# Two gated cross-attention and mixture-of-experts blocks over batched latents

A Trainium2 kernel in Tile, and a series of changes to it. Each change is traced through the code, then its result is given.

The kernel keeps eight batches of 100 latents in the `xs` tiles and updates them in place. The first attention either projects and attends to all 722 context rows (`attend_to_all`) or, when the mask leaves few rows, gathers them two batches at a time (`attend_to_few`), interleaving matmul steps from the list `fill` with the softmax; both add a normalised output projection to `xs`. A router then picks two experts a token, `dispatch` computes on VectorE which slot and row each token takes, and `Mixture` gathers rows, runs the expert matmuls through PSUM and scatters gated results with accumulating indirect DMAs. A second attention and a second mixture follow. Tile derives every semaphore from the accesses to tiles, and tiles of one tag share that tag's `bufs` slots.

## The inputs

The reference program's inputs, by name, type and shape:

~~~text
x: float32 [8, 100, 512]
ctx_1024: float32 [8, 722, 512]
mask_BxS2_bk0: bool [8, 722]
g_xattn: float32 [2]
g_ffn: float32 [2]
L0_xattn_ln_x_g: float32 [512]
L0_xattn_ln_x_b: float32 [512]
L0_xattn_ln_l_g: float32 [512]
L0_xattn_ln_l_b: float32 [512]
L0_xattn_Wq: float32 [512, 1024]
L0_xattn_Wkv: float32 [512, 2048]
L0_xattn_Wout: float32 [1024, 512]
L0_xattn_ln_o_g: float32 [512]
L0_xattn_ln_o_b: float32 [512]
L0_ffn_router_w: float32 [512, 4]
L0_ffn_router_b: float32 [4]
L0_ffn_w1: float32 [4, 512, 2048]
L0_ffn_w3: float32 [4, 512, 2048]
L0_ffn_w2: float32 [4, 2048, 512]
L1_xattn_Wq: float32 [512, 512]
L1_xattn_bq: float32 [512]
L1_xattn_Wk: float32 [512, 512]
L1_xattn_bk: float32 [512]
L1_xattn_Wv: float32 [512, 512]
L1_xattn_bv: float32 [512]
L1_xattn_Wo: float32 [512, 512]
L1_xattn_bo: float32 [512]
L1_ffn_Wg: float32 [8, 512]
L1_ffn_W1: float32 [8, 1024, 512]
L1_ffn_W2: float32 [8, 1024, 512]
L1_ffn_W3: float32 [8, 512, 1024]
~~~

## The kernel

This version passes the check below. Parts that the changes do not touch are left out, as marked.

~~~python
from contextlib import ExitStack
import concourse.bass as bass
import concourse.tile as tile
from concourse import mybir
from concourse._compat import with_exitstack
from concourse.masks import make_identity
FP = mybir.dt.float32
BF = mybir.dt.bfloat16
U8 = mybir.dt.uint8
I32 = mybir.dt.int32
AF = mybir.ActivationFunctionType
ALU = mybir.AluOpType
AX = mybir.AxisListType
PSUM = bass.MemoryType.PSUM
P = 128
B = 8
S = 100
D = 512
KC = D // P
NT = B * S
HALF = NT // 2
CTX = 722
KEYS = CTX + S
KH = KEYS // 2
# ... lines 25 to 27 left out
STRIDE = 16
M1 = CTX // STRIDE
E0, F0 = 4, 2048
E1, F1 = 8, 1024
FG = 512
EPS = 1e-5
BIG = 1e30
FEW = P
FK = S + FEW
PAIRS = B // 2
WHOLE = 2 * P
EARLY0, EARLY1 = 6, 5
SLOTS0 = (2, 0, 4, (2 * NT - WHOLE + E0 * (WHOLE - 1)) // WHOLE, 192)
SLOTS1 = (2, 4, 3, (2 * NT - 2 * EARLY1 * S // E1 + E1 * (WHOLE - 1)) // WHOLE, 160)
LEAD = 2 * P
FMAX = 3.4028234663852886e38
CT = [(t * P, min(P, CTX - t * P)) for t in range((CTX + P - 1) // P)]
KT_ = [(t * P, min(P, KEYS - t * P)) for t in range((KEYS + P - 1) // P)]
NKT = len(KT_)
V_XG, V_XB, V_LG, V_LB, V_BQ, V_BK, V_BV = range(7)
R_OG, R_OB, R_BO = range(3)
# ... lines 49 to 76 left out
):
    nc = tc.nc
    const = ctx.enter_context(tc.tile_pool(name="const", bufs=1))
    state = ctx.enter_context(tc.tile_pool(name="state", bufs=1))
    small = ctx.enter_context(tc.tile_pool(name="small", bufs=4))
    dram = ctx.enter_context(tc.tile_pool(name="dram", bufs=1, space=bass.MemoryType.DRAM))
    ident = const.tile([P, P], FP, name="ident")
    make_identity(nc, ident)
    neg_half = const.tile([P, 8], FP, name="neg_half")
    nc.gpsimd.memset(neg_half, -0.5)
    keep = ctx.enter_context(tc.tile_pool(name="keep", bufs=1))
    k1T = keep.tile([P, H1 // 4, B * M1], FP, name="k1T")
    v1T = keep.tile([P, H1 // 4, B * M1], FP, name="v1T")
    lg0 = state.tile([S, B, E0], FP, name="lg0")
    outp = tc.alloc_tile_pool(name="a_out", bufs=1, side="right")
    wpool = tc.alloc_tile_pool(name="a_w", bufs=1)
    prep = tc.alloc_tile_pool(name="p_w", bufs=1, side="right")
    m8 = prep.tile([PAIRS, 2 * CTX], U8, name="m8")
    nc.sync.dma_start(m8, mask.rearrange("(i j) t -> i (j t)", j=2))
    xs = [state.tile([S, D], FP, tag=f"x{b}", name=f"x{b}") for b in range(B)]
    def load_x(*bs):
        for b in bs:
            nc.sync.dma_start(xs[b], x[b])
    load_x(0, 1)
    vp = const.tile([P, 7, KC], FP, name="vp")
    nc.sync.dma_start(vp, vecs_p)
    gt = const.tile([P, 4], FP, name="gt")
# ... lines 104 to 107 left out
    wq = wpool.tile([P, KC, IN0], FP, name="wq")
    wo = outp.tile([P, IN0 // P, D], FP, name="wo")
    oT0 = outp.tile([P, IN0 // P, 2 * S], FP, name="oT0")
# ... lines 111 to 114 left out
    def row(i, name, pool=const):
        t = pool.tile([S, D], FP, name=name)
        return t, lambda: nc.sync.dma_start(t, vecs_r[i].partition_broadcast(S))
    og, load_og = row(R_OG, "og", outp)
    ob, load_ob = row(R_OB, "ob", outp)
    bo, load_bo = row(R_BO, "bo")
    rb = const.tile([S, E0], FP, name="rb")
    rw = const.tile([P, KC, E0], FP, name="rw")
    wg = const.tile([P, KC, E1], FP, name="wg")
    wkv_r = wkv0.rearrange("(kc p) n -> p kc n", p=P)
    def load_kv0(pool, tag, i, bufs=1):
        t = pool.tile([P, KC, 512], FP, tag=tag, name="wkv", bufs=bufs)
        nc.sync.dma_start(t, wkv_r[:, :, bass.ts(i, 512)])
        return t
    def load_rest():
        nc.sync.dma_start(wo, wo0.rearrange("(c p) n -> p c n", p=P))
        load_x(*range(4, B))
        load_og()
        load_ob()
        load_bo()
        nc.sync.dma_start(rb, router_b.partition_broadcast(S))
        nc.sync.dma_start(rw, router_w.rearrange("(kc p) e -> p kc e", p=P))
        nc.sync.dma_start(wg, f1_wg.rearrange("(kc p) e -> p kc e", p=P))
        load_blank()
    def fold_gates():
        for v in (og, ob):
            nc.gpsimd.tensor_scalar(v, v, t_attn[0][:S], None, ALU.mult)
        nc.gpsimd.tensor_scalar(bo, bo, t_attn[1][:S], None, ALU.mult)
    ones = const.tile([P, P], FP, name="ones")
    nc.gpsimd.memset(ones, 1.0)
    below = const.tile([P, P], FP, name="below")
# ... lines 146 to 149 left out
    lanes = const.tile([P, WHOLE], FP, name="lanes")
# ... lines 151 to 154 left out
    tokens = const.tile([P, 2 * B], FP, name="tokens")
# ... lines 156 to 159 left out
    nothing = const.tile([1, 512], BF, name="nothing")
    nc.vector.memset(nothing, 0.0)
    zeros = const.tile([P, E1], FP, name="zeros")
    nc.vector.memset(zeros, 0.0)
    spare = const.tile([P, 2 * P // 4], FP, name="spare")
# ... lines 165 to 168 left out
    xnd = dram.tile([LEAD + NT, D], FP, name="xnd")
    xr = dram.tile([LEAD + NT, D], FP, name="xr")
    blank = const.tile([P, P], FP, name="blank")
# ... lines 172 to 178 left out
    def token_rows(b):
        return bass.ds(LEAD + b * S, S)
    ranks = {}
    for e in (E0, E1):
        r = const.tile([P, B, e], FP, name=f"rank{e}")
# ... lines 184 to 186 left out
    again = const.tile([P, E1, B], FP, name="again")
    nc.gpsimd.memset(again, 1.0)
    nc.gpsimd.memset(again[:, :, 0:1], 0.0)
    def stats(src, n, mv, i):
        st = small.tile([P, 6], FP, tag="st", name="st", bufs=8)
# ... lines 192 to 201 left out
    lane = wpool.tile([P, 1], FP, name="lane")
# ... lines 203 to 206 left out
    cum = wpool.tile([PAIRS, 2 * CTX], FP, name="cum")
    cum_d = dram.tile([PAIRS, 2 * CTX], FP, name="cum_d")
    most = wpool.tile([1, 1], I32, name="most")
    with ExitStack() as ph:
        ps_c = ph.enter_context(tc.tile_pool(name="p_ps", bufs=1, space=PSUM))
        nc.vector.tensor_copy(cum, m8)
        nc.vector.tensor_tensor_scan(cum, cum, cum, 0.0, ALU.add, ALU.max)
        pm = ps_c.tile([1, 512], FP, name="pm")
# ... lines 215 to 217 left out
        top = prep.tile([1, 1], FP, name="top")
# ... lines 219 to 222 left out
        wv = [load_kv0(wpool, "wv0", 2)]
        nc.sync.dma_start(cum0, cum_d[0].partition_broadcast(P))
        wv.append(load_kv0(wpool, "wv1", 3))
    prep.release()
    few = nc.values_load(most, min_val=0, max_val=2 * CTX)
    def norm_latents(bs, las):
        for src in ([xs[b] for b in bs], las):
            mv = small.tile([P, 2, 2], FP, tag="mv2", name="mv2", bufs=4)
            for j in range(2):
                stats(src[j], S, mv, j)
            rstd(mv, S, 0, 2)
            for j in range(2):
                normalize(las[j], src[j], mv, S, j)
# ... lines 236 to 239 left out
    def project_parts(b, cuts, ps, tag, work, y_tag="y", y_bufs=1):
        n = IN0 // P
        py = ps.tile([P, 512], FP, tag=tag, name="py")
        for c in range(n):
            if c in cuts:
                yield
            nc.tensor.matmul(
                py[:S], oT0[:, c, bass.ts(b % 2, S)], wo[:, c, :], start=(c == 0), stop=(c == n - 1)
            )
        add_normed(b, py, work, y_tag, y_bufs)
    def project_out(b, *where):
        for _ in project_parts(b, (), *where):
            pass
    def project_pair(bs, ps, tag, work, turned):
        pys = []
        def products(hf):
            pt = ps.tile([P, 512], FP, tag=tag, name="py_w")
            for i in range(2):
                for c in range(IN0 // P):
                    nc.tensor.matmul(
                        pt[:, bass.ts(i, 2 * S)],
                        wo[:, c, bass.ts(2 * hf + i, P)],
                        oT0[:, c, :],
                        start=(c == 0),
                        stop=(c == IN0 // P - 1),
                    )
            yT = work.tile([P, 2, 2 * S], FP, tag=turned, name="yT0")
            nc.scalar.copy(yT.rearrange("p i s -> p (i s)"), pt[:, : 4 * S])
            return yT
        def back(hf, yT):
            for j in range(2):
                if not hf:
                    pys.append(ps.tile([P, 512], FP, tag=tag, name="py"))
                for i in range(2):
                    nc.tensor.transpose(
                        pys[j][:S, bass.ts(2 * hf + i, P)], yT[:, i, bass.ts(j, S)], ident
                    )
        yTs = []
        yield 5.4, lambda: yTs.append(products(0))
        def second():
            yTs.append(products(1))
            back(0, yTs[0])
        yield 5.6, second
        def last():
            back(1, yTs[1])
            for j, b in enumerate(bs):
                add_normed(b, pys[j], work, "y", 1)
        yield 0.5, last
    def add_normed(b, py, work, y_tag, y_bufs):
        mv = small.tile([P, 1, 2], FP, tag="mv", name="mv", bufs=6)
        stats(py[:S], S, mv, 0)
        rstd(mv, S, 0)
        y = work.tile([S, D], FP, tag=y_tag, name=f"y{b}", bufs=y_bufs)
# ... lines 293 to 299 left out
    def norm_rows(b, work, acc, queue):
        mv = small.tile([P, 1, 2], FP, tag="mv", name="mv", bufs=6)
        stats(xs[b], S, mv, 0)
        rstd(mv, S, 0)
        xn = work.tile([S, D], FP, tag="xn", name=f"xn{b}", bufs=1)
# ... lines 305 to 308 left out
    def route(b, ps, tag, work, w, lg, acc, copy, queue, xn=None):
        if xn is None:
            xn = norm_rows(b, work, acc, queue)
        pt = ps.tile([P, 512], FP, tag=tag, name="pt_r")
# ... lines 313 to 316 left out
        xT = work.tile([P, KC * S], FP, tag="xTb", name=f"xTb{b}", bufs=1)
# ... lines 318 to 327 left out
    def over(t, e):
        return t.unsqueeze(2).to_broadcast([*t.shape, e])
# ... lines 330 to 386 left out
    class First:
        def __init__(self, E, early, lg, gates, t_gate):
            self.E, self.early, self.lg, self.gates, self.t_gate = E, early, lg, gates, t_gate
            self.rows = state.tile([P, 2], I32, name=f"f_rows{E}")
            self.gate = state.tile([P, 2], FP, name=f"f_gate{E}")
            self.e = state.tile([1, 1], I32, name=f"f_e{E}")
            self.e_late = state.tile([1, 1], I32, name=f"f_el{E}")
            self.taken = state.tile([P, E], FP, name=f"f_taken{E}")
        def find(self, space, ps, tag):
# ... lines 396 to 402 left out
            def by_token(k):
                return q[:S, k].rearrange("p e b -> p b e")
# ... lines 405 to 409 left out
            pp = ps.tile([P, 512], FP, tag=tag, name="pp_f")
# ... lines 411 to 447 left out
            pe = ps.tile([P, 512], FP, tag=tag, name="pe_f")
# ... lines 449 to 467 left out
    lg1 = state.tile([S, B, E1], FP, name="lg1")
    first0 = First(E0, EARLY0, lg0, gates_0, t_ffn[0])
    first1 = First(E1, EARLY1, lg1, gates_1, t_ffn[1])
    def keys_values_1(chunks, weights, load, ps, tags):
        state_ = {}
        def step(c, kc):
            if (c, kc) == (chunks[0], 0):
                state_["w"] = weights()
            if kc == 0:
                state_["p"] = [ps.tile([P, 512], FP, tag=tag, name="pkv1") for tag in tags]
# ... lines 478 to 493 left out
        for c in chunks:
            for kc in range(KC):
                yield 1.3, lambda c=c, kc=kc: step(c, kc)
    def heads_into(t, c, kc):
        t = t[:, : 4 * B * M1].rearrange("p (r n) -> p r n", r=4)
        nc.sync.dma_start(t, ctx_heads[c, kc])
        return t
    def half_square(t, src, h):
        nc.sync.dma_start(t, src[:, bass.ts(h, D // 2)].rearrange("(c p) n -> p c n", p=P))
        return t
    def load_heads():
        spare_ = wq.rearrange("p k n -> p (k n)").rearrange("p (i n) -> p i n", i=2)
        def load(c, kc):
            if kc < 2:
                t = wv[kc]
                t = t.rearrange("p k n -> p (k n)")
            else:
                t = spare_[:, kc - 2]
            return heads_into(t, c, kc)
        return load
    def load_square(t, src):
        nc.sync.dma_start(t, src.rearrange("(c p) n -> p c n", p=P))
        return t
    def attend_to_all():
        ph = ExitStack()
        ld = ph.enter_context(tc.tile_pool(name="a_ld", bufs=3))
        kvp = ph.enter_context(tc.tile_pool(name="a_kv", bufs=1))
        work = ph.enter_context(tc.tile_pool(name="a_work", bufs=2))
        ps_mm = ph.enter_context(tc.tile_pool(name="a_mm", bufs=3, space=PSUM))
        ps_s = ph.enter_context(tc.tile_pool(name="a_s", bufs=1, space=PSUM))
        ps_t = ph.enter_context(tc.tile_pool(name="a_t", bufs=2, space=PSUM))
        ps_o = ph.enter_context(tc.tile_pool(name="a_o", bufs=1, space=PSUM))
        def prepare(b):
            kvT = kvp.tile([P, KC, KEYS], FP, tag="kvT", name=f"kvT{b}")
            m8 = ld.tile([S, CTX], U8, tag="m8", name=f"m8_{b}", bufs=2)
            nc.sync.dma_start(m8, mask[b].partition_broadcast(S))
            bias = work.tile([S, KEYS], FP, tag="bias", name=f"bias{b}")
            nc.gpsimd.tensor_scalar(bias[:, :CTX], m8, BIG, -BIG, ALU.mult, ALU.add)
            nc.gpsimd.memset(bias[:, CTX:], 0.0)
            for g0 in (0, 4):
# ... lines 534 to 537 left out
                for i, (t0, n) in enumerate(group):
                    ct = ld.tile([P, D], FP, tag="ct", name=f"ct{b}_{g0 + i}", bufs=4)
                    nc.sync.dma_start(ct[:n], ctx_in[b, t0 : t0 + n, :])
                    mv = small.tile([P, 1, 2], FP, tag="mv", name="mv", bufs=6)
# ... lines 542 to 545 left out
                for kc in range(KC):
                    pt = ps_mm.tile([P, 512], FP, tag="mm", name="pt_c")
# ... lines 548 to 560 left out
            la = ld.tile([S, D], FP, tag="la", name=f"la{b}", bufs=1)
            mv = small.tile([P, 1, 2], FP, tag="mv", name="mv", bufs=6)
# ... lines 563 to 565 left out
            mv = small.tile([P, 1, 2], FP, tag="mv", name="mv", bufs=6)
# ... lines 567 to 569 left out
            pt = ps_mm.tile([P, 512], FP, tag="mm", name="pt_l")
# ... lines 571 to 583 left out
            qT = work.tile([P, IN0 // P, S], FP, tag="qT", name=f"qT{b}")
            for g in range(2):
                pq = ps_mm.tile([P, 512], FP, tag="mm", name="pq")
# ... lines 587 to 602 left out
        def project_k(b, kvT, c):
            kT = work.tile([P, KEYS], FP, tag="kT", name=f"kT{b}_{c}", bufs=2)
            for hf in range(2):
                pk = ps_mm.tile([P, 512], FP, tag="mm", name="pk")
# ... lines 607 to 616 left out
        def project_v(b, kvT, hf):
            v = kvp.tile([P, NKT, 512], FP, tag="v", name=f"v{b}_{hf}", bufs=2)
            for t, (k0, n) in enumerate(KT_):
                pv = ps_mm.tile([P, 512], FP, tag="mm", name="pv")
# ... lines 621 to 633 left out
        def softmax(h, qT, kT, bias, sums):
            r = slice((h % 2) * D0, (h % 2) * D0 + D0)
            ps = ps_s.tile([P, 2, 512], FP, tag="s", name="ps_s")
            for hf in range(2):
                nc.tensor.matmul(
                    ps[:S, hf, :KH],
                    qT[r, h // 2, :],
                    kT[r, bass.ts(hf, KH)],
                    start=True,
                    stop=True,
                )
            pr = work.tile([S, KEYS], FP, tag="pr", name="pr", bufs=2)
            nmax = small.tile([S, 1], FP, tag="nmax", name="nmax")
            nc.vector.tensor_tensor_reduce(
                out=pr.rearrange("p (f k) -> p f k", f=2),
                in0=ps[:S, :, :KH],
                in1=bias.rearrange("p (f k) -> p f k", f=2),
                scale=-1.0,
                scalar=FMAX,
                op0=ALU.add,
                op1=ALU.min,
                accum_out=nmax,
            )
            nc.scalar.activation(
                pr, pr, AF.Exp, bias=nmax, scale=-1.0, accum_out=sums[:, h : h + 1]
            )
            return pr
        def weigh(h, pr, v, po):
            prT = work.tile([P, NKT, S], FP, tag="prT", name="prT")
            for t0, t1 in ((0, 4), (4, NKT)):
                pt = ps_t.tile([P, 512], FP, tag="t", name="ps_t")
# ... lines 665 to 687 left out
        def finish_half(b, hf, po, sums, oT):
            rs = small.tile([S, 8], FP, tag="rs", name="rs")
            nc.vector.reciprocal(rs, sums[:, bass.ts(hf, 8)])
            o = work.tile([S, 512], FP, tag="o", name=f"o{b}_{hf}")
# ... lines 692 to 697 left out
            pt = ps_t.tile([P, 512], FP, tag="t", name="ps_ot")
# ... lines 699 to 707 left out
        wk = [load_kv0(kvp, "wk", i, 2) for i in range(2)]
# ... lines 709 to 711 left out
        for b in range(B):
            kvT, bias, qT = ready
            sums = work.tile([S, H0], FP, tag="sums", name=f"sums{b}")
# ... lines 715 to 717 left out
            for hf in range(2):
                po = ps_o.tile([P, 512], FP, tag="o", name=f"po{b}_{hf}")
# ... lines 720 to 739 left out
        space = kvp.tile([P, NKT, 512], FP, tag="v", name="space", bufs=2)
        for _ in first0.find(space.rearrange("p t n -> p (t n)"), ps_mm, "mm"):
            pass
        for _, step in keys_values_1(
            (0, 1),
            lambda: [
                half_square(
                    kvp.tile([P, KC, 512], FP, tag="wk", name="wkv1", bufs=2)[:, :, : D // 2], w, 0
# ... lines 748 to 755 left out
    def attend_to_few():
        ph = ExitStack()
        ld = ph.enter_context(tc.tile_pool(name="f_ld", bufs=2))
        kvp = ph.enter_context(tc.tile_pool(name="f_kv", bufs=2))
        work = ph.enter_context(tc.tile_pool(name="f_work", bufs=2))
        ps_s = ph.enter_context(tc.tile_pool(name="f_s", bufs=1, space=PSUM))
        index = kvp.tile([P, PAIRS], I32, name="index", bufs=1)
        counts = kvp.tile([P, PAIRS, 2], FP, name="counts", bufs=1)
# ... lines 764 to 767 left out
        def find(i, space):
            nc.scalar.copy(
                counts[:, i], space.rearrange("p (b t) -> p b t", b=2)[:, :, CTX - 1]
            )
            at = small.tile([P, 1], FP, tag="at", name="at")
            nc.vector.memset(at, 0.0)
            nc.vector.tensor_scalar(
                space, space, lane, None, ALU.is_le, ALU.add, accum_out=at,
            )
            nc.vector.tensor_scalar(
                index[:, i : i + 1], at, float(2 * CTX - 1), float(i * 2 * CTX),
                ALU.min, ALU.add,
            )
        las = [las0] + [None] * (PAIRS - 1)
        def latents_of(i):
            if i < PAIRS:
                bs = (2 * i, 2 * i + 1)
                las[i] = [
                    ld.tile([S, D], FP, tag=f"la{j}", name=f"la{b}", bufs=1)
# ... lines 787 to 789 left out
        class Pair:
            def __init__(self, i):
# ... lines 792 to 794 left out
                flat = kvp.tile([P, KC * n + FEW], FP, tag="kvT", name=f"kvT{i}", bufs=1)
# ... lines 796 to 800 left out
                self.qT = kvp.tile([P, IN0 // P, 2, S], FP, tag="qT", name=f"qT{i}")
                self.kT = kvp.tile([P, IN0 // P, S + FK], FP, tag="kT", name=f"kT{i}")
                self.v = kvp.tile([P, 3, IN0], FP, tag="v", name=f"v{i}")
            def fetch(self):
                i = self.i
                self.ct = ld.tile([P, D], FP, tag="ct", name=f"ct{i}", bufs=1)
                nc.gpsimd.indirect_dma_start(
                    out=self.ct,
                    out_offset=None,
                    in_=ctx_in.rearrange("b t d -> (b t) d"),
                    in_offset=bass.IndirectOffsetOnAxis(ap=index[:, i : i + 1], axis=0),
                )
# ... lines 813 to 824 left out
            def norm_context(self):
                i = self.i
                mv = small.tile([P, 1, 2], FP, tag="mv", name="mv", bufs=6)
                stats(self.ct, P, mv, 0)
                rstd(mv, P, 0)
                normalize(self.ct, self.ct, mv, P, 0)
                self.bias = []
                for j in range(2):
                    bias = work.tile([S, FK], FP, tag=f"bias{j}", name=f"bias{i}_{j}")
                    lat = bias[:, :S] if j == 0 else bias[:, FEW:]
                    own = bias[:, S:] if j == 0 else bias[:, :FEW]
                    nc.gpsimd.memset(lat, 0.0)
                    nc.gpsimd.tensor_scalar(
                        own, lanes[:S, :FEW], counts[:S, i, j : j + 1], -BIG,
                        ALU.is_ge, ALU.mult,
                    )
                    self.bias.append(bias)
                other = work.tile([S, FEW], FP, tag="cT", name=f"other{i}")
                nc.gpsimd.tensor_scalar(
                    other, lanes[:S, :FEW], counts[:S, i, 0:1], -BIG, ALU.is_lt, ALU.mult,
                )
                nc.gpsimd.tensor_tensor(
                    self.bias[1][:, :FEW], self.bias[1][:, :FEW], other, ALU.add
                )
            def features(self, src, n, k0, g, o):
                pt = ps_mm.tile([P, 512], FP, tag="mm", name="pt_f")
# ... lines 851 to 859 left out
            def latents(self):
                for j in range(2):
                    self.features(las[self.i][j], S, j * FK, V_LG, V_LB)
            def context(self):
                self.features(self.ct, P, S, V_XG, V_XB)
            def queries(self, c0):
                pq = ps_mm.tile([P, 512], FP, tag="mm", name="pq_f")
# ... lines 867 to 880 left out
            def keys(self, c):
                pk = ps_mm.tile([P, 512], FP, tag="mm", name="pk_f")
# ... lines 883 to 891 left out
            def values(self, t, hf):
                k0, n = ((0, S), (S, FEW), (FK, S))[t]
                pv = ps_mm.tile([P, 512], FP, tag="mm", name="pv_f")
# ... lines 895 to 903 left out
        def softmax(p, c):
            ps = ps_s.tile([P, 2, 512], FP, tag="s", name="ps_sf")
            for j in range(2):
                for r in range(2):
                    rows = bass.ts(r, D0)
                    nc.tensor.matmul(
                        ps[:S, r, bass.ts(j, FK)],
                        p.qT[rows, c, j, :],
                        p.kT[rows, c, bass.ds(j * S, FK)],
                        start=True,
                        stop=True,
                    )
            pr = work.tile([S, 2, 2, FK], FP, tag="pr", name="pr_f")
            sm = small.tile([S, 2, 2], FP, tag="smf", name="sm_f")
            for j in range(2):
                for r in range(2):
                    nmax = small.tile([S, 1], FP, tag="nmaxf", name="nmax", bufs=8)
                    nc.vector.tensor_tensor_reduce(
                        out=pr[:, r, j],
                        in0=ps[:S, r, bass.ts(j, FK)],
                        in1=p.bias[j],
                        scale=-1.0,
                        scalar=FMAX,
                        op0=ALU.add,
                        op1=ALU.min,
                        accum_out=nmax,
                    )
                    nc.scalar.activation(
                        pr[:, r, j], pr[:, r, j], AF.Exp, bias=nmax, scale=-1.0,
                        accum_out=sm[:, r, j : j + 1],
                    )
            nc.vector.reciprocal(sm, sm)
            nc.vector.tensor_tensor(
                pr, pr, sm.unsqueeze(3).to_broadcast([S, 2, 2, FK]), ALU.mult
            )
            return c, pr
        def weigh(p, c, pr, po):
            pl = ps_t.tile([P, 512], FP, tag="tl", name="ps_tl")
            pc = ps_t.tile([P, 512], FP, tag="tc", name="ps_tc")
# ... lines 943 to 954 left out
            lT = work.tile([S, 2, 2, S], FP, tag="lT", name="lT")
            nc.vector.tensor_copy(lT.rearrange("p r j s -> p (r j s)"), pl[:S, : 4 * S])
            cT = work.tile([P, 2, 2 * S], FP, tag="cT", name="cT")
# ... lines 958 to 978 left out
        ps_mm = ph.enter_context(tc.tile_pool(name="f_mm", bufs=3, space=PSUM))
        ps_t = ph.enter_context(tc.tile_pool(name="f_t", bufs=1, space=PSUM))
        ps_o = ph.enter_context(tc.tile_pool(name="f_o", bufs=1, space=PSUM))
# ... lines 982 to 984 left out
        wk = [load_kv0(kvp, "wk", i, 2) for i in range(2)]
# ... lines 986 to 994 left out
        kv1 = keys_values_1(
            (0, 1),
            lambda: [
                half_square(
                    kvp.tile([P, KC, 512], FP, tag="wk", name="wkv1")[:, :, : D // 2], w, 0
# ... lines 1000 to 1006 left out
        for i in range(PAIRS):
            fill = before
            following = None
            if i + 1 < PAIRS:
# ... lines 1011 to 1013 left out
                following.fetch()
                following.norm_context()
                steps = list(following.steps())
                steps.insert(9, (0.3, lambda i=i: latents_of(i + 2)))
                fill = fill + steps
            else:
                space = kvp.tile([P, IN0 // P, S + FK], FP, tag="kT", name="space")
                choice = first0.find(space.rearrange("p c n -> p (c n)"), ps_mm, "mm")
                kv = list(kv1)
                c = (0.5, lambda: next(choice, None))
                norms, routes = routes
                fill = fill + norms[:1] + kv[:2] + routes[:1] + norms[1:] + kv[2:3] + routes[1:]
                fill += [c, kv[3], kv[4], c, c, kv[5], c, kv[6], c, kv[7], c]
                routes = ()
            if routes:
                norms, routes = routes
                fill = fill + norms[:1] + routes[:1] + norms[1:] + routes[1:]
            whole = sum(cost for cost, _ in fill)
            done = cost = 0
            last = po = None
            n = IN0 // P
            def finish(c, pr):
                nonlocal po
                if c % 2 == 0:
                    po = ps_o.tile([P, 512], FP, tag="o", name="po_f")
                weigh(pair, c, pr, po)
                if c % 2:
                    nc.scalar.copy(
                        oT0[:, c - 1 : c + 1].rearrange("p c s -> p (c s)"), po[:, : 4 * S]
                    )
            for c in range(n):
                now = softmax(pair, c)
                if following is None and c == n - 1:
                    parts = project_parts(EARLY0, (3, n - 2), ps_mm, "mm", work)
                    fill.insert(-1, (0, lambda: next(parts)))
                while done < len(fill) and (cost < whole * (c + 1) / n or c == n - 1):
                    cost += fill[done][0]
                    fill[done][1]()
                    done += 1
                if last is not None:
                    finish(*last)
                last = now
            if following is None:
                next(parts)
                finish(*last)
                next(parts, None)
                for _ in choice:
                    pass
                break
            finish(*last)
            before = list(project_pair(pair.bs, ps_mm, "mm", work, "cT"))
            rows = {}
            def normed_rows(b, rows=rows):
                rows[b] = norm_rows(b, work, xr, nc.gpsimd)
            def routed(b, rows=rows):
                route(
                    b, ps_mm, "mm", work, rw, lg0, xr, nc.vector.tensor_copy, nc.gpsimd, rows[b]
                )()
            routes = (
                [(0.1, lambda b=b, f=normed_rows: f(b)) for b in pair.bs],
                [(1.5, lambda b=b, f=routed: f(b)) for b in pair.bs],
            )
# ... lines 1076 to 1082 left out
    wts = ctx.enter_context(tc.tile_pool(name="wts", bufs=2))
    kv1 = ctx.enter_context(tc.tile_pool(name="kv1", bufs=1))
    ein = ctx.enter_context(tc.tile_pool(name="ein", bufs=2))
    def weight(tag, src, bufs=2):
        t = wts.tile([P, 4, 512], FP, tag=tag, name=tag, bufs=bufs)
        if len(src.shape) == 3:
            nc.sync.dma_start(t, src.rearrange("o (c p) n -> p (o c) n", p=P))
        else:
            nc.sync.dma_start(t, src.rearrange("(c p) n -> p c n", p=P))
        return t
    def dispatch(E, slots, first, wk_, ps_pool):
        n_mid, n128, _, n256, middle = slots
        base = 2 * n_mid + n128
        n = base + 2 * n256
        v = nc.vector
        m1, s1, m2, s2 = first.gates(
            lambda name, shape: wk_.tile(shape, FP, tag=name, name=name), first.lg
        )
        yield
        s12 = wk_.tile([S, 2, B, E], FP, tag="s12", name="s12")
        v.tensor_copy(s12[:, 0], s1)
        v.tensor_copy(s12[:, 1], s2)
        sel = wk_.tile([S, E, B], FP, tag="sel", name="sel")
        v.tensor_tensor(sel.rearrange("p e b -> p b e"), s1, s2, ALU.add)
        pp = ps_pool.tile([P, 512], FP, tag="m", name="pp")
# ... lines 1108 to 1112 left out
        cnt = wk_.tile([P, 2, E, B], FP, tag="cnt", name="cnt")
        v.tensor_copy(cnt.rearrange("p k e b -> p (k e b)"), pp[:, : 2 * E * B])
        upto = wk_.tile([P, E, B], FP, tag="upto", name="upto")
# ... lines 1116 to 1122 left out
        def vec(name, k=1):
            return wk_.tile([P, k, E], FP, tag=name, name=name)
        def halved(dst, src, bits, name):
            i = wk_.tile(list(src.shape), I32, tag=name, name=name)
# ... lines 1127 to 1132 left out
        halved(q, tot, 8, "q_i")
        left = vec("left")
        v.scalar_tensor_tensor(left, q, -float(WHOLE), tot, ALU.mult, ALU.add)
        some = vec("some")
        v.tensor_scalar(some, left, 0.0, None, ALU.is_gt)
        put = vec("put", 2)
        v.tensor_scalar(put[:, 1], left[:, 0], float(P), None, ALU.is_le)
        v.tensor_tensor(put[:, 1], put[:, 1], some[:, 0], ALU.mult)
        v.tensor_scalar(put[:, 0], left[:, 0], float(middle), None, ALU.is_le)
        v.tensor_tensor(put[:, 0], put[:, 0], some[:, 0], ALU.mult)
        v.tensor_tensor(put[:, 0], put[:, 0], put[:, 1], ALU.subtract)
        ends = vec("ends", 3)
        def running(k, src):
            v.tensor_tensor_scan(ends[:, k], src, zeros[:, :E], 0.0, ALU.add, ALU.add)
        for k, have in ((0, n_mid), (1, n128)):
            running(k, put[:, k])
            fit = vec(f"fit{k}")
            v.tensor_scalar(fit[:, 0], ends[:, k], float(have), None, ALU.is_le)
            v.tensor_tensor(put[:, k], put[:, k], fit[:, 0], ALU.mult)
        apart = vec("apart")
        v.tensor_tensor(apart[:, 0], put[:, 0], put[:, 1], ALU.add)
        yield
        used = vec("used")
        v.tensor_tensor(used, q, some, ALU.add)
        v.tensor_tensor(used, used, apart, ALU.subtract)
        running(2, used[:, 0])
        main = vec("main")
        v.tensor_tensor(main[:, 0], ends[:, 2], used[:, 0], ALU.subtract)
        v.tensor_scalar(main, main, 2.0, float(base), ALU.mult, ALU.add)
        rest = vec("rest_")
        v.tensor_scalar(rest[:, 0], ends[:, 0], 2.0, -2.0, ALU.mult, ALU.add)
        v.tensor_tensor(rest[:, 0], rest[:, 0], put[:, 0], ALU.mult)
        at = vec("at")
        v.scalar_tensor_tensor(
            at[:, 0], ends[:, 1], float(2 * n_mid - 1), put[:, 1], ALU.add, ALU.mult
        )
        v.tensor_tensor(rest, rest, at, ALU.add)
        v.scalar_tensor_tensor(rest, q, -2.0, rest, ALU.mult, ALU.add)
        v.tensor_tensor(rest, rest, main, ALU.subtract)
        v.tensor_tensor(rest, rest, apart, ALU.mult)
        def grid(t):
            return t[:S].to_broadcast([S, B, E])
        yield
        row = wk_.tile([S, B, E], FP, tag="row", name="row")
        v.tensor_tensor(upto[:S], upto[:S], cnt[:S, 0], ALU.subtract)
        v.tensor_tensor(upto[:S], upto[:S], cnt[:S, 1], ALU.add)
        v.tensor_tensor(
            row, upto[:S].rearrange("p e b -> p b e"),
            first.taken[:S].unsqueeze(1).to_broadcast([S, B, E]), ALU.subtract,
        )
        at2 = wk_.tile([S, 2, B, E], FP, tag="at2", name="at2")
        halved(at2[:, 0], row, 7, "row_i")
        v.scalar_tensor_tensor(at2[:, 1], at2[:, 0], -float(P), row, ALU.mult, ALU.add)
        far = wk_.tile([S, B, E], FP, tag="far", name="far")
        v.scalar_tensor_tensor(far, grid(q), 2.0, at2[:, 0], ALU.mult, ALU.is_le)
        v.tensor_tensor(far, far, grid(rest), ALU.mult)
        v.tensor_tensor(far, far, grid(main), ALU.add)
        v.tensor_tensor(at2[:, 0], at2[:, 0], far, ALU.add)
        yield
        hl = wk_.tile([S, 2, 2, B], FP, tag="hl", name="hl")
        for k in range(2):
            t = wk_.tile([S, 2, B, E], FP, tag="pick", name="pick")
            v.tensor_tensor(
                t, s12, at2[:, k].unsqueeze(1).to_broadcast([S, 2, B, E]), ALU.mult
            )
            v.tensor_reduce(hl[:, k], t, AX.X, ALU.add)
        g = wk_.tile([S, 2, B], FP, tag="g", name="g")
        v.tensor_scalar_mul(g[:, 0], m1, first.t_gate[:S])
        v.tensor_scalar_mul(g[:, 1], m2, first.t_gate[:S])
        yield
        def wide(t, n):
            return t.rearrange("p c b -> p (c b)").unsqueeze(2).to_broadcast([S, 2 * B, n])
        of = wk_.tile([S, 2 * B, 2, n], FP, tag="of", name="of")
# ... lines 1206 to 1214 left out
        pe = ps_pool.tile([P, 512], FP, tag="m", name="pe")
        at3 = wide(hl[:, 1], P)
        group = D // P
        for h in range(2 * B // group):
            place = wk_.tile([S, group, P], FP, tag="xn", name="place")
# ... lines 1220 to 1234 left out
        plan = wk_.tile([1, m + 1], FP, tag="plan", name="plan")
        k0 = 0
        for k, have in ((0, n_mid), (1, n128), (2, n256)):
            if not have:
                continue
            past = wk_.tile([1, have, E], FP, tag=f"past{k}", name="past")
# ... lines 1241 to 1251 left out
        plan_i = kv1.tile([1, m + 1], I32, tag=f"plan{E}", name="plan_i")
        v.tensor_copy(plan_i, plan)
        rows = kv1.tile([P, n], I32, tag="rows", name="rows")
        free = wk_.tile([P, n], FP, tag="free", name="free")
        v.scalar_tensor_tensor(free, pe[:, :n], 0.0, spare[:, :n], ALU.is_equal, ALU.mult)
        v.scalar_tensor_tensor(rows, pe[:, :n], -1.0, free, ALU.add, ALU.add)
        gate = kv1.tile([P, n], FP, tag="gate", name="gate")
        v.tensor_copy(gate, pe[:, n : 2 * n])
        return rows, gate, plan_i
    class Mixture:
        def __init__(self, F, slots, first, w, acc, wa, wb, wc):
            self.E, self.F, self.slots, self.first = first.E, F, slots, first
            self.w, self.acc, self.wa, self.wb, self.wc = w, acc, wa, wb, wc
            self.w0 = []
        def expert(self, at):
            return nc.sync.value_load(at, min_val=0, max_val=self.E - 1)
        def weights(self, e, fg, k0=0, k1=3):
            cols = bass.ts(fg, FG)
            pick = bass.ds(e, 1)
            these = (
                ("w1", self.wa[pick, :, cols]),
                ("w3", self.wb[pick, :, cols]),
                ("w2", self.wc[pick, cols, :]),
            )
            return [weight(tag, w, bufs=3) for tag, w in these[k0:k1]]
        def fetch(self, rows, k0, T, upto=B):
            xts = []
            for k in range(k0, k0 + (T + P - 1) // P):
                xt = ein.tile([P, D], FP, tag="xt", name="xt", bufs=4)
                nc.gpsimd.indirect_dma_start(
                    out=xt,
                    out_offset=None,
                    in_=xnd[: LEAD + upto * S],
                    in_offset=bass.IndirectOffsetOnAxis(ap=rows[:, k : k + 1], axis=0),
                )
                xts.append(xt)
            return xts
        def begin_rows(self):
            self.xts = self.fetch(self.first.rows, 0, WHOLE, self.first.early)
        def begin_weights(self, upto=3):
            self.e = self.expert((self.first.e_late if self.w0 else self.first.e)[0:1, 0:1])
            self.w0 += self.weights(self.e, 0, len(self.w0), upto)
        def run(self, before, late, ahead, pace, between=None, ending=None):
            E, F, first = self.E, self.F, self.first
            ph = ExitStack()
            hid = ph.enter_context(tc.tile_pool(name="e_hid", bufs=2))
            wk_ = ph.enter_context(tc.tile_pool(name="e_wk", bufs=2))
            dw = ph.enter_context(tc.tile_pool(name="e_dw", bufs=1))
            ps = ph.enter_context(tc.tile_pool(name="e_ps", bufs=2, space=PSUM))
            n_mid, n128, always, n256, middle = self.slots
            sizes = [middle] * n_mid + [P] * n128 + [WHOLE] * n256
            firsts = [sum((t + P - 1) // P for t in sizes[:j]) for j in range(len(sizes))]
            def transposed(xts):
                xT = ein.tile([P, KC, WHOLE], FP, tag="xTs", name="xTs", bufs=2)
                for t, xt in enumerate(xts):
                    pt = ps.tile([P, 512], FP, tag="m", name="pt_s")
# ... lines 1308 to 1315 left out
            def slot(e, w0, T, xT, rows, gate, k0, step, before_last):
                cuts = [(t, min(P, T - t)) for t in range(0, T, P)]
                pys = [ps.tile([P, 512], FP, tag="y", name="py_e") for _ in cuts]
# ... lines 1319 to 1348 left out
                for fg in range(F // FG):
                    w1, w3, w2 = w0 if fg == 0 and w0 else self.weights(e, fg)
                    hT = hid.tile([P, FG // P, WHOLE], FP, tag="hT", name="hT")
                    for i in range(FG // P):
                        pa = ps.tile([P, 512], FP, tag="a", name="pa")
                        pb = ps.tile([P, 512], FP, tag="b", name="pb")
# ... lines 1355 to 1363 left out
                        sg = wk_.tile([P, WHOLE], FP, tag="sg", name="sg")
# ... lines 1365 to 1378 left out
                if turned:
                    yT = wk_.tile([P, KC, T], FP, tag="yT", name="yT", bufs=1)
# ... lines 1381 to 1384 left out
                def finish():
                    earlier = None
                    for i, ((c, n), py) in enumerate(zip(cuts, pys)):
                        k = k0 + i
                        if turned:
                            py = ps.tile([P, 512], FP, tag="m", name="py_t")
                            for d in range(KC):
                                nc.tensor.transpose(
                                    py[:n, bass.ts(d, P)], yT[:, d, c : c + n], ident
                                )
                        y = wk_.tile([P, D], FP, tag="ye", name="ye")
                        nc.vector.tensor_scalar_mul(y[:n], py[:n], gate[:n, k : k + 1])
                        add = nc.gpsimd.indirect_dma_start(
                            out=self.acc,
                            out_offset=bass.IndirectOffsetOnAxis(
                                ap=rows[:n, k : k + 1], axis=0
                            ),
                            in_=y[:n],
                            in_offset=None,
                            compute_op=ALU.add,
                        )
                        if earlier is not None:
                            tc.declare_no_dep(
                                add.ins, earlier.ins, reason="rows of one slot are different"
                            )
                        earlier = add
# ... lines 1411 to 1477 left out
    wq_1 = kv1.tile([P, KC, D], FP, name="wq_1")
    wo_1 = kv1.tile([P, KC, D], FP, name="wo_1")
    apart = [
        [kv1.tile([P, H1 // 4, 4, M1], FP, name=f"apart{k}{i}") for i in range(2)]
        for k in "kv"
    ]
    mix = Mixture(F0, SLOTS0, first0, rw, xr, f0_w1, f0_w3, f0_w2)
    mix.begin_rows()
    mix.begin_weights()
    for t in apart[0] + apart[1]:
        nc.gpsimd.memset(t, 0.0)
    load_square(wq_1, wq1)
    load_square(wo_1, wo1)
    def last_outputs(ps, work):
        for b in range(EARLY0 + 1, B):
            project_out(b, ps, "m", work)
            yield
    spaces = {}
    def between():
        outp.release()
        spaces["xn"] = tc.alloc_tile_pool(name="xn1", bufs=4, side="right")
        spaces["heads"] = tc.alloc_tile_pool(name="heads", bufs=1, side="right")
    def ending(ps):
        pieces = [(c, kc) for c in (2, 3) for kc in range(KC)]
        tiles = {}
        for c, kc in pieces[:3]:
            t = spaces["heads"].tile([P, 4 * B * M1], FP, name=f"ch{c}{kc}")
            tiles[c, kc] = heads_into(t, c, kc)
        w = wts.tile([P, KC, 512], FP, tag="w1", name="wkv1", bufs=3)
        w = [half_square(w[:, :, bass.ts(i, D // 2)], m, 1) for i, m in enumerate((wk1, wv1))]
        for (c, kc), tag in zip(pieces[3:], ("w3", "w2", "w1", "w3", "w2")):
            t = wts.tile([P, KC, 512], FP, tag=tag, name="ch", bufs=3)
# ... lines 1510 to 1520 left out
    with ExitStack() as ph:
        att = ph.enter_context(tc.tile_pool(name="c_att", bufs=1))
        wk_ = ph.enter_context(tc.tile_pool(name="c_wk", bufs=2))
        ps_s = ph.enter_context(tc.tile_pool(name="c_s", bufs=2, space=PSUM))
        ps_t = ph.enter_context(tc.tile_pool(name="c_t", bufs=2, space=PSUM))
        ps_o = ph.enter_context(tc.tile_pool(name="c_o", bufs=1, space=PSUM))
        mix = Mixture(F1, SLOTS1, first1, wg, out, f1_w1, f1_w2, f1_w3)
        xT = att.tile([P, KC, NT], FP, name="xT1")
        qT = att.tile([P, KC, NT], FP, name="q1T")
        heads = (S, 2, 8, M1)
        def normed(b):
            mv = small.tile([P, 1, 2], FP, tag="mv", name="mv", bufs=6)
            stats(xs[b], S, mv, 0)
            root = rstd(mv, S, 0)
            xn = spaces["xn"].tile([P, D], FP, tag="xn", name=f"xn1_{b}")[:S]
            normalize(xn, xs[b], mv, S, 0)
            pt = ps_s.tile([P, 2, 512], FP, tag="s", name="pt_x")
# ... lines 1538 to 1546 left out
        def queries_1(hf, c):
            pq = ps_t.tile([P, 512], FP, tag="t", name="pq1")
# ... lines 1549 to 1560 left out
        def set_apart(b):
# ... lines 1562 to 1569 left out
            vals = wk_.tile([2 * M1, H1 // 4, 2, 2 * D1], FP, tag="vals", name="vals")
            for h in range(2):
                pt = ps_t.tile([P, 512], FP, tag="t", name="pt_v")
# ... lines 1573 to 1583 left out
        def scores_1(b, keys):
            ps = ps_s.tile([P, 2, 512], FP, tag="s", name="ps_s1")
# ... lines 1586 to 1594 left out
            mx = wk_.tile([S, 2, 8], FP, tag="mx", name="mx", bufs=1)
            nc.vector.tensor_reduce(mx, sv, AX.X, ALU.max)
            pr = wk_.tile(list(heads), FP, tag="pr1", name="pr1")
# ... lines 1598 to 1602 left out
        def divide_1(pr):
            sm = wk_.tile([S, 2, 8], FP, tag="sm", name="sm", bufs=1)
# ... lines 1605 to 1609 left out
        def transposed_1(pr):
            flat = pr.rearrange("p a h k -> p (a h k)")
            prT = wk_.tile([2 * M1, H1 // 2, S], FP, tag="prT1", name="prT1")
            for g in range(2):
                pt = ps_t.tile([P, 512], FP, tag="t", name="ps_t1")
# ... lines 1615 to 1625 left out
        def weigh_1(vals, prT):
            po = ps_o.tile([P, 512], FP, tag="o", name="po1")
# ... lines 1628 to 1637 left out
            oT = ein.tile([P, KC, WHOLE], FP, tag="xTs", name="oT1", bufs=2)[:, :, :S]
            nc.scalar.copy(oT, po[:, : KC * S].rearrange("p (c s) -> p c s", s=S))
            return oT
        def project_1(b, oT):
            py = ps_o.tile([P, 512], FP, tag="y", name="py1")
# ... lines 1643 to 1708 left out
def kernel(**inputs):
# ... lines 1710 to 1713 left out
    def columns(*names):
        return np.stack([a[n].reshape(KC, P).T for n in names], axis=1)
# ... lines 1716 to 1754 left out
    for name, v in arrays.items():
        v = np.ascontiguousarray(v)
        given[f"in_{name}_dram"] = v
        args.append(
            nc.dram_tensor(
# ... lines 1760 to 1762 left out
    args.append(nc.dram_tensor("out_dram", (LEAD + NT, D), FP, kind="ExternalOutput").ap())
# ... lines 1764 to 1768 left out
~~~

## The check

Each version is built for the chip and then run in the instruction-level simulator with its race detector on. The run must end, and the outputs must be finite and agree with the reference within bounds. A version can fail by a data race (a PSUM bank conflict among them), a semaphore race, a deadlock, NaN or inf, wrong values, a read of memory that it has not written, or a refusal by the build. The simulator fills memory that was never written with NaN and refuses most reads of bytes that still belong to an earlier tile. Tile gives a tile its slot at its first write; tiles of one tag take their slots in the order in which the code first writes them, while other ready work may be reordered; a deadlock over slots is found when the kernel is built.

## Change 1, to the kernel above

This one passes the check and is taken as given; some later changes start from it.

~~~diff
--- before.py
+++ after.py
@@ -1023,7 +1023,7 @@
                 c = (0.5, lambda: next(choice, None))
                 norms, routes = routes
                 fill = fill + norms[:1] + kv[:2] + routes[:1] + norms[1:] + kv[2:3] + routes[1:]
-                fill += [c, kv[3], kv[4], c, c, kv[5], c, kv[6], c, kv[7], c]
+                fill += [c, kv[3], kv[4], c, c, kv[5], c, c, kv[6], c, kv[7], c]
                 routes = ()
             if routes:
                 norms, routes = routes
@@ -1045,7 +1045,7 @@
                 now = softmax(pair, c)
                 if following is None and c == n - 1:
                     parts = project_parts(EARLY0, (3, n - 2), ps_mm, "mm", work)
-                    fill.insert(-1, (0, lambda: next(parts)))
+                    fill = fill + [(0, lambda: next(parts))]
                 while done < len(fill) and (cost < whole * (c + 1) / n or c == n - 1):
                     cost += fill[done][0]
                     fill[done][1]()
@@ -1057,8 +1057,6 @@
                 next(parts)
                 finish(*last)
                 next(parts, None)
-                for _ in choice:
-                    pass
                 break
             finish(*last)
             before = list(project_pair(pair.bs, ps_mm, "mm", work, "cT"))
~~~

## Change 2, on top of change 1

~~~diff
--- before.py
+++ after.py
@@ -122,8 +122,8 @@
     rw = const.tile([P, KC, E0], FP, name="rw")
     wg = const.tile([P, KC, E1], FP, name="wg")
     wkv_r = wkv0.rearrange("(kc p) n -> p kc n", p=P)
-    def load_kv0(pool, tag, i, bufs=1):
-        t = pool.tile([P, KC, 512], FP, tag=tag, name="wkv", bufs=bufs)
+    def load_kv0(pool, tag, i):
+        t = pool.tile([P, KC, 512], FP, tag=tag, name="wkv", bufs=2)
         nc.sync.dma_start(t, wkv_r[:, :, bass.ts(i, 512)])
         return t
     def load_rest():
@@ -220,9 +220,9 @@
         nc.vector.tensor_copy(most, top)
         nc.gpsimd.dma_start(cum_d, cum)
         cum0 = wo.rearrange("p c n -> p (c n)")[:, : 2 * CTX]
-        wv = [load_kv0(wpool, "wv0", 2)]
+        wv = [load_kv0(wpool, "wv", 2)]
         nc.sync.dma_start(cum0, cum_d[0].partition_broadcast(P))
-        wv.append(load_kv0(wpool, "wv1", 3))
+        wv.append(load_kv0(wpool, "wv", 3))
     prep.release()
     few = nc.values_load(most, min_val=0, max_val=2 * CTX)
     def norm_latents(bs, las):
@@ -705,7 +705,7 @@
                 pt[:, : 4 * S].rearrange("p (c s) -> p c s", s=S),
             )
         load_x(2, 3)
-        wk = [load_kv0(kvp, "wk", i, 2) for i in range(2)]
+        wk = [load_kv0(kvp, "wk", i) for i in range(2)]
         load_rest()
         fold_gates()
         ready = prepare(0)
@@ -982,7 +982,7 @@
         pair = Pair(0)
         find(0, cum0)
         pair.fetch()
-        wk = [load_kv0(kvp, "wk", i, 2) for i in range(2)]
+        wk = [load_kv0(kvp, "wk", i) for i in range(2)]
         load_x(2, 3)
         load_rest()
         pair.norm_context()
~~~

The change puts the two value weight tiles under one tag `wv` with two buffers and fixes `bufs=2` inside `load_kv0`. Two things are to be checked: whether both `wv` tiles keep a slot of their own through their last use, the views in `load_heads` included, and whether every `load_kv0` call left in either branch agrees with two slots for its tag.

The phase asks for two tiles of tag `wv` in `wpool`: `wv = [load_kv0(wpool, "wv", 2)]` and `wv.append(load_kv0(wpool, "wv", 3))`. `load_kv0` now passes `bufs=2`, which overrides the pool's `bufs=1`. Each tile is 4 x 512 fp32 values a partition, 8 KiB, so the tag takes 16 KiB, as the two one-buffer tags did.

The two loads are the first writes and take one slot each: two tiles, two slots. In `load_heads`, `t = wv[kc]` followed by `rearrange` is a view of an existing tile and asks for no slot. Its DMA is one more tracked access, so the release waits for it, and Tile orders it after earlier reads of the same bytes.

The other calls are `load_kv0(kvp, "wk", i)` for two values of `i` in each branch. They used to pass 2 and now get the fixed 2. The later `wkv1` tiles of tag `wk` pass `bufs=2` in `attend_to_all` and inherit `bufs=2` from `f_kv` in `attend_to_few`. Every printed request for tag `wv` or `wk` gets two slots.

Verdict: it passes the check.

Result: the version passed the check.

## Change 3, to the kernel above

~~~diff
--- before.py
+++ after.py
@@ -38,7 +38,7 @@
 WHOLE = 2 * P
 EARLY0, EARLY1 = 6, 5
 SLOTS0 = (2, 0, 4, (2 * NT - WHOLE + E0 * (WHOLE - 1)) // WHOLE, 192)
-SLOTS1 = (2, 4, 3, (2 * NT - 2 * EARLY1 * S // E1 + E1 * (WHOLE - 1)) // WHOLE, 160)
+SLOTS1 = (4, 3, 2, (2 * NT - 2 * EARLY1 * S // E1 + E1 * (WHOLE - 1)) // WHOLE, 160)
 LEAD = 2 * P
 FMAX = 3.4028234663852886e38
 CT = [(t * P, min(P, CTX - t * P)) for t in range((CTX + P - 1) // P)]
@@ -1094,6 +1094,8 @@
         n_mid, n128, _, n256, middle = slots
         base = 2 * n_mid + n128
         n = base + 2 * n256
+        over_ = middle - P
+        assert 2 * over_ <= P
         v = nc.vector
         m1, s1, m2, s2 = first.gates(
             lambda name, shape: wk_.tile(shape, FP, tag=name, name=name), first.lg
@@ -1141,6 +1143,13 @@
         v.tensor_scalar(put[:, 0], left[:, 0], float(middle), None, ALU.is_le)
         v.tensor_tensor(put[:, 0], put[:, 0], some[:, 0], ALU.mult)
         v.tensor_tensor(put[:, 0], put[:, 0], put[:, 1], ALU.subtract)
+        two = vec("two")
+        v.tensor_scalar(two[:, 0], left[:, 0], float(2 * over_), None, ALU.is_le)
+        v.tensor_tensor(two[:, 0], two[:, 0], some[:, 0], ALU.mult)
+        had = vec("had")
+        v.tensor_scalar(had[:, 0], q[:, 0], 0.0, None, ALU.is_gt)
+        v.tensor_tensor(two[:, 0], two[:, 0], had[:, 0], ALU.mult)
+        v.scalar_tensor_tensor(put[:, 0], two[:, 0], 2.0, put[:, 0], ALU.mult, ALU.add)
         ends = vec("ends", 3)
         def running(k, src):
             v.tensor_tensor_scan(ends[:, k], src, zeros[:, :E], 0.0, ALU.add, ALU.add)
@@ -1149,8 +1158,13 @@
             fit = vec(f"fit{k}")
             v.tensor_scalar(fit[:, 0], ends[:, k], float(have), None, ALU.is_le)
             v.tensor_tensor(put[:, k], put[:, k], fit[:, 0], ALU.mult)
+            if not k:
+                v.tensor_tensor(two[:, 0], two[:, 0], fit[:, 0], ALU.mult)
+                v.tensor_tensor(put[:, 1], put[:, 1], two[:, 0], ALU.subtract)
+                v.tensor_tensor(q, q, two, ALU.subtract)
         apart = vec("apart")
         v.tensor_tensor(apart[:, 0], put[:, 0], put[:, 1], ALU.add)
+        v.tensor_tensor(apart, apart, two, ALU.subtract)
         yield
         used = vec("used")
         v.tensor_tensor(used, q, some, ALU.add)
@@ -1160,8 +1174,9 @@
         v.tensor_tensor(main[:, 0], ends[:, 2], used[:, 0], ALU.subtract)
         v.tensor_scalar(main, main, 2.0, float(base), ALU.mult, ALU.add)
         rest = vec("rest_")
-        v.tensor_scalar(rest[:, 0], ends[:, 0], 2.0, -2.0, ALU.mult, ALU.add)
-        v.tensor_tensor(rest[:, 0], rest[:, 0], put[:, 0], ALU.mult)
+        v.tensor_tensor(rest[:, 0], ends[:, 0], put[:, 0], ALU.subtract)
+        v.tensor_tensor(put[:, 0], put[:, 0], two[:, 0], ALU.subtract)
+        v.scalar_tensor_tensor(rest[:, 0], rest[:, 0], 2.0, put[:, 0], ALU.mult, ALU.mult)
         at = vec("at")
         v.scalar_tensor_tensor(
             at[:, 0], ends[:, 1], float(2 * n_mid - 1), put[:, 1], ALU.add, ALU.mult
@@ -1289,7 +1304,8 @@
         def begin_rows(self):
             self.xts = self.fetch(self.first.rows, 0, WHOLE, self.first.early)
         def begin_weights(self, upto=3):
-            self.e = self.expert((self.first.e_late if self.w0 else self.first.e)[0:1, 0:1])
+            if not self.w0:
+                self.e = self.expert(self.first.e[0:1, 0:1])
             self.w0 += self.weights(self.e, 0, len(self.w0), upto)
         def run(self, before, late, ahead, pace, between=None, ending=None):
             E, F, first = self.E, self.F, self.first
@@ -1489,7 +1505,7 @@
     load_square(wq_1, wq1)
     load_square(wo_1, wo1)
     def last_outputs(ps, work):
-        for b in range(EARLY0 + 1, B):
+        for b in range(EARLY0, B):
             project_out(b, ps, "m", work)
             yield
     spaces = {}
~~~

The change resizes `SLOTS1`, lets `dispatch` give an expert two middle slots, keeps the first expert register in `begin_weights`, and starts `last_outputs` at `EARLY0`. Two things are to be checked: whether `at2` gives every token of an expert with `two` set its own row within that expert's slots, and whether batch `EARLY0` gets its projection added to `xs` exactly once on each path.

With `SLOTS1`, `middle` is 160 and `over_` is 32. A middle slot spans two columns of `rows`; its `cuts` are 128 rows and 32 rows, and `finish` scatters `rows[:n, k : k + 1]`. Where `two` is set, `q` has lost one and `put[:, 0]` is 2, so 256 + `left` tokens go to two middle slots. `at2[:, 0]` is the block number plus `far`, so blocks 0, 1 and 2 land in successive columns. Block 1 puts 128 tokens in a column of which 32 rows are used: 96 are dropped.

`EARLY0` is 6. In `attend_to_few`, three `next` calls run `project_parts(EARLY0, (3, n - 2), ps_mm, "mm", work)` to its `add_normed`. `last_outputs` now covers 6 and 7, and `project_out` for 6 multiplies the same half of `oT0` and adds again.

The second addition needs no special expert counts, whereas the dropped rows need `two`. It is also met first: `dispatch` needs batch 7's logits, and batch 7 is projected after this repeat. Batch 6 carries its projection twice.

Verdict: it gives wrong values.

Result: the version gave wrong values.

~~~text
output 0 (8, 100, 512): relative error 2.145e-01 (under 2e-2 is asked for); farthest at (6, 29, 72): -5.242020606994629 for -1.9658886194229126
~~~

## Change 4, on top of change 2

~~~diff
--- before.py
+++ after.py
@@ -505,7 +505,7 @@
         spare_ = wq.rearrange("p k n -> p (k n)").rearrange("p (i n) -> p i n", i=2)
         def load(c, kc):
             if kc < 2:
-                t = wv[kc]
+                t = wpool.tile([P, KC, 512], FP, tag="wv", name="ch", bufs=2)
                 t = t.rearrange("p k n -> p (k n)")
             else:
                 t = spare_[:, kc - 2]
~~~

The change makes `load_heads` write the first two head pieces of each chunk into new tiles of tag `wv` instead of into `wv[kc]`. Two things are to be checked: whether the slots of the old `wv` tiles, read in both `attend_to_all` and `attend_to_few`, can be released before the new tiles' first writes, and whether two slots suffice for the order in which `keys_values_1` loads and reads.

The two `load_kv0` calls with tag `wv` fill both slots before `few = nc.values_load(most, min_val=0, max_val=2 * CTX)`: two held, none free. A slot comes back with its tile's release, which depends on every accessor of that tile, and the old tiles have readers in `attend_to_all` and in `attend_to_few`. `few` is a run-time value, so both alternatives are built, and a conditional block is scheduled as one unit with no outside instruction interleaved. A release that waits for readers in both blocks cannot fall inside either.

Within one chunk, `kc` 0 and 1 ask for one new tile each, while 2 and 3 use views of `wq` through `spare_`. Two slots would match that demand, but only if they were free.

The circle is then closed. The first new tile is first written by `nc.sync.dma_start(t, ctx_heads[c, kc])` inside a block and needs one slot of two. Both slots wait for the old tiles' releases. Those wait until both blocks are scheduled, and the block cannot be finished without this DMA.

Verdict: it deadlocks.

Result: the version deadlocked.

~~~text
DeadlockException: Deadlock detected!
Tile ch_7056 (needed by I-7057, InstDMACopy from kernel.py::499) is waiting for a slot of tag 'wv' of pool 'a_w' (bufs=2); all of that tag's slots are held by wkv_169, wkv_172.
If the tiles on a line above must be live at the same time, raise bufs= for their tag or give some of them another tag.
  line 1762, in kernel: with tile.TileContext(nc) as tc:
~~~

## Change 5, on top of change 1

~~~diff
--- before.py
+++ after.py
@@ -1043,21 +1043,13 @@
                     )
             for c in range(n):
                 now = softmax(pair, c)
-                if following is None and c == n - 1:
-                    parts = project_parts(EARLY0, (3, n - 2), ps_mm, "mm", work)
-                    fill = fill + [(0, lambda: next(parts))]
-                while done < len(fill) and (cost < whole * (c + 1) / n or c == n - 1):
+                while done < len(fill) and cost < whole * (c + 1) / n:
                     cost += fill[done][0]
                     fill[done][1]()
                     done += 1
                 if last is not None:
                     finish(*last)
                 last = now
-            if following is None:
-                next(parts)
-                finish(*last)
-                next(parts, None)
-                break
             finish(*last)
             before = list(project_pair(pair.bs, ps_mm, "mm", work, "cT"))
             rows = {}
~~~

The change removes `project_parts` and the early `break` from the last pair in `attend_to_few` and lets the cost test alone drive `fill`. Two things are to be checked: whether the projection of batch `EARLY0` is still added to `xs[EARLY0]` before it is used, with `last_outputs` starting at `EARLY0 + 1`, and whether the cost test still runs every step of `fill`.

`EARLY0` is 6, in the last pair, batches 6 and 7. In the version it starts from, `project_parts(EARLY0, (3, n - 2), ps_mm, "mm", work)` multiplies `oT0` by `wo` for batch 6 and ends in `add_normed`. Now the last pair runs on to `before = list(project_pair(pair.bs, ps_mm, "mm", work, "cT"))`. Building that list only collects pairs of a cost and a function; the matmuls lie inside `products` and `back`, called by those functions. `before` is consumed by `fill = before` at the top of the next iteration, and `i` has reached `PAIRS - 1`.

The cost test does no harm to the last pair's list. At `c == n - 1` the bound is `whole`, and the list ends in `c`, whose cost is 0.5. Before that step `cost` is about 0.5 below `whole`, so it runs.

The fault is therefore the first place. `last_outputs` covers `range(EARLY0 + 1, B)`, batch 7 alone. `xs[6]` goes into the router, the mixtures and the second attention without its first attention output, and batch 6 comes out wrong.

Verdict: it gives wrong values.

Result: the version gave wrong values.

~~~text
output 0 (8, 100, 512): relative error 2.183e-01 (under 2e-2 is asked for); farthest at (6, 51, 72): 1.1656564474105835 for -2.3141160011291504
~~~

## Change 6, to the kernel above

~~~diff
--- before.py
+++ after.py
@@ -1289,7 +1289,8 @@
         def begin_rows(self):
             self.xts = self.fetch(self.first.rows, 0, WHOLE, self.first.early)
         def begin_weights(self, upto=3):
-            self.e = self.expert((self.first.e_late if self.w0 else self.first.e)[0:1, 0:1])
+            if not self.w0:
+                self.e = self.expert(self.first.e[0:1, 0:1])
             self.w0 += self.weights(self.e, 0, len(self.w0), upto)
         def run(self, before, late, ahead, pace, between=None, ending=None):
             E, F, first = self.E, self.F, self.first
@@ -1489,7 +1490,7 @@
     load_square(wq_1, wq1)
     load_square(wo_1, wo1)
     def last_outputs(ps, work):
-        for b in range(EARLY0 + 1, B):
+        for b in range(EARLY0, B):
             project_out(b, ps, "m", work)
             yield
     spaces = {}
~~~

The change makes `begin_weights` read the expert only on its first call, from `first.e`, and starts `last_outputs` at `EARLY0` instead of `EARLY0 + 1`. Two things are to be checked: whether the value kept in `self.e` stays valid for every later weight load, and whether `project_parts` and `project_out` together add batch `EARLY0`'s projection to `xs[EARLY0]` exactly once.

`expert` is an `nc.sync.value_load`, and `weights` uses its result in `pick = bass.ds(e, 1)` for loads on the same `nc.sync` queue. On the first call `self.w0` is empty, so `self.first.e` is read just as before. On a later call `self.e` is kept, and `self.weights(self.e, 0, len(self.w0), upto)` picks the remaining weights with that same value. The `w1`, `w3` and `w2` of the slot therefore belong to one expert. For the first mixture, `mix.begin_weights()` asks for all three in one call.

`EARLY0` is 6. In `attend_to_few`, `parts` is `project_parts(EARLY0, (3, n - 2), ps_mm, "mm", work)`: one `next` from `fill` stops at chunk 3, `next(parts)` stops at chunk `n - 2`, and `next(parts, None)` runs the last two chunks and then `add_normed`. Batch 6 is complete there.

`last_outputs` now runs `project_out` for 6 and 7. For 6 it exhausts a fresh `project_parts` generator over the same operands, `oT0[:, c, bass.ts(b % 2, S)]` and `wo`, and reaches `add_normed` again. `xs[6]` holds the projection twice, so batch 6 is wrong from there on.

Verdict: it gives wrong values.

Result: the version gave wrong values.

~~~text
output 0 (8, 100, 512): relative error 2.144e-01 (under 2e-2 is asked for); farthest at (6, 29, 72): -5.242020606994629 for -1.9658886194229126
~~~
